# A change to a kernel

A Trainium2 kernel in raw Bass. Each change is traced through the code before it is run; then its result is given, and at the end why.

## The inputs

From the reference program:

~~~python
kernel_name = 'mk_gnn_preln_d2_gnn_r32_623a99'
~~~

The reference program's inputs, by name, type and shape:

~~~text
x: float32 [3125, 64]
src: int32 [103125]
dst: int32 [103125]
edge_attr_64: float32 [103125, 64]
edge_weight: float32 [103125]
L0_gnn_We1: float32 [192, 64]
L0_gnn_be1: float32 [64]
L0_gnn_We2: float32 [64, 64]
L0_gnn_be2: float32 [64]
L0_gnn_We3: float32 [64, 64]
L0_gnn_be3: float32 [64]
L0_gnn_Wn1: float32 [128, 64]
L0_gnn_bn1: float32 [64]
L0_gnn_Wn2: float32 [64, 64]
L0_gnn_bn2: float32 [64]
L0_gnn_Wn3: float32 [64, 64]
L0_gnn_bn3: float32 [64]
L1_gnn_var_u: float32 [64, 8]
L1_gnn_var_c: float32 [8]
L1_gnn_var_w: float32 [8, 64, 64]
L1_gnn_var_b: float32 [64]
~~~

## The kernel

This version passes the check below. Parts that the changes do not touch are left out, as marked.

~~~python
from contextlib import ExitStack
import concourse.bass as bass
from concourse import mybir
F32 = mybir.dt.float32
I32 = mybir.dt.int32
BF16 = mybir.dt.bfloat16
ALU = mybir.AluOpType
ACT = mybir.ActivationFunctionType
AX_X = mybir.AxisListType.X
N = 3125
E = 103125
D = 64
M = 8
P = 125
NB = N // P
NT = E // P
TG = 3
NG = NT // TG
GE = TG * P
PAIRS = NG // 2
TRASH = N
LANES = 128
ROWS = N + 2 * P
IC = 75
NIC = NT // IC
DC = D + 1
# ... lines 27 to 32 stand in the diff
WP = WG * PARTS
ROUND = 1.5 * 2.0 ** 23
CB = 4
NCH = -(-NB // CB)
CW = CB * P
OB = 7
NOC = -(-NB // OB)
# ... lines 40 to 43 left out
HW = HV + 2 * LL
def chunk_blocks(c):
    return range(c * CB, min(NB, c * CB + CB))
def chunk_cols(c):
    return c * CW, min(N, c * CW + CW)
def out_blocks(c):
    return c * OB, min(NB, c * OB + OB)
def build_gnn(nc, a, out):
# ... lines 52 to 54 left out
    tB3 = nc.dram_tensor("table_dst_parts", (N * PARTS, D), BF16, kind="Internal").ap()
    tU3 = nc.dram_tensor("table_logit_src_parts", (N * PARTS, M), BF16, kind="Internal").ap()
# ... lines 57 to 62 left out
    tK = nc.dram_tensor("keys", (E + LL,), I32, kind="Internal").ap()
    sum0 = [nc.dram_tensor(f"sum0_{q}", (ROWS, DC), F32, kind="Internal").ap() for q in range(TG)]
    sum1 = [nc.dram_tensor(f"sum1_{q}", (ROWS, D), F32, kind="Internal").ap() for q in range(TG)]
    with ExitStack() as ctx:
        def sb(name, shape, dt=F32):
            return ctx.enter_context(nc.sbuf_tensor(name, shape, dt))
        def sem(name):
            return ctx.enter_context(nc.semaphore(name))
        bank = [ctx.enter_context(nc.psum_tensor(f"bank{k}", [128, 512], F32)) for k in range(8)]
# ... lines 72 to 80 left out
        wn1a = sb("wn1a", [D, D])
        wn2 = sb("wn2", [DC, D])
        wn3 = sb("wn3", [DC, D])
        w_z = sb("w_z", [DC, M, D])
        w_u = sb("w_u", [DC, 2 * M])
        vb = sb("vb", [P, D])
# ... lines 87 to 92 stand in the diff
        src_i = sb("src_i", [P, NT + RB * TG], I32)
        dst_i = sb("dst_i", [P, NT + RB * TG], I32)
        src_f = sb("src_f", [P, NT])
        dst_f = sb("dst_f", [P, NT])
        wgt = sb("wgt", [P, NT])
        key_back = sb("key_back", [P, NT])
# ... lines 99 to 101 left out
        first_of = sb("first_of", [1, NG], I32)
        span = sb("span", [P, 4])
        flag = sb("flag", [1, 8])
        flag_i = sb("flag_i", [1, 2], I32)
        deg = sb("deg", [P, 2, NB])
        deg_up = sb("deg_up", [P, 2, NB])
        upto = sb("upto", [P, 3])
        start_i = sb("start_i", [LANES, NB], I32)
        key_own = sb("key_own", [P, NT])
        HK = sb("HK", [P, RB, TG, LL], I32)
# ... lines 112 to 118 stand in the diff
        hT = sb("hT", [DC, N])
        sT = sb("sT", [DC, N])
        nT2 = sb("nT2", [DC, N])
        ab = sb("ab", [P, 2, NB, D])
        smf = sb("sm", [LANES, NB * HW])
        urow = sb("urow", [P, NB, M])
        tab_a, tab_b = ab[:, 0], ab[:, 1]
        abf = ab[:].rearrange("p h b f -> p (h b f)")
        sq = tab_a
        sT_of = sT[:].rearrange("c (p b) -> c b p", b=NB)
# ... lines 129 to 134 stand in the diff
        rows = smf[:].rearrange("p (b f) -> p b f", b=NB)
        lists = rows[:, :, HV:HW]
        hv = rows[0:P, :, 0:HV]
        X = sb("X", [128, RB, TG, 2 * D])
        XT = sb("XT", [128, RB, GE])
        H1 = sb("H1", [DC, RB, GE])
        H2 = sb("H2", [P, RB, TG, DC])
        KBT = sb("KBT", [WP, RB, GE], I32)
        OD = sb("OD", [WP, GE])
        one_col = sb("one_col", [WP, 1])
        OT = sb("OT", [WP, RB, GE], BF16)
        BW = sb("BW", [WP, RB, D], BF16)
        OE = sb("OE", [P, RB, TG, WG])
        slot_s = sb("slot_s", [LANES, RB, TG], I32)
        G = sb("G", [LANES, RB, TG, HW])
# ... lines 150 to 153 left out
        R = sb("R", [DC, M, RB, WG])
        L = sb("L", [P, RB, TG, M])
        EX = sb("EX", [P, RB, TG, M])
# ... lines 157 to 161 left out
        slot_d = sb("slot_d", [P, 2, TG], I32)
        slot_c = sb("slot_c", [P, 2, TG], I32)
        Gf = G[0:P].rearrange("p j q f -> p (j q f)")
        KB = Gf[:, 0:2 * GE].bitcast(I32).rearrange("p (j e) -> p j e", j=2)
        S = Gf[:, 2 * GE:4 * GE].rearrange("p (j q e) -> p j q e", j=2, q=TG)
        SL = Gf[:, 4 * GE:5 * GE].rearrange("p (q e) -> p q e", q=TG)
        C = Gf[:, 5 * GE:5 * GE + 2 * TG * DC].rearrange("p (j q f) -> p j q f", j=2, q=TG)
# ... lines 169 to 173 left out
        zero = Zf[:, 0:(NB + 1) * DC].rearrange("p (b f) -> p b f", f=DC)
        key_w = Zf[0:IC, 0:2 * NIC * P].rearrange("p (c e t) -> p c e t", e=P, t=2)
        key_raw = found[0:IC].rearrange("p n t -> p (n t)")[:, 0:NIC * P].rearrange("p (c e) -> p c e", e=P)
        b_parts = G[0:P].rearrange("p j q f -> p (j q f)").bitcast(BF16)[:, 0:NB * PARTS * D].rearrange(
            "p (b k f) -> p b k f", k=PARTS, f=D)
        u_parts = sb("u_parts", [P, NB, PARTS, M], BF16)
        u_rest = sb("u_rest", [P, NB, M])
        key_int = h[0:IC].rearrange("p b f -> p (b f)")[:, 0:NIC * P].bitcast(I32).rearrange("p (c e) -> p c e", e=P)
# ... lines 182 to 184 left out
        const_ready = sem("const_ready")
# ... lines 186 to 191 left out
        tA_out = sem("tA_out")
# ... lines 193 to 198 left out
        gat_a = [[sem(f"gather{l}_a{j}") for j in range((RB, 2)[l])] for l in range(2)]
# ... lines 200 to 204 left out
        sum_dve, sum_pe, sum_act = sem("sum_dve"), sem("sum_pe"), sem("sum_act")
        sum1_dve = sem("sum1_dve")
        sT_ready = sem("sT_ready")
        flag_ready = sem("flag_ready")
        proof_ready = sem("proof_ready")
        win_dve = sem("win_dve")
# ... lines 211 to 216 stand in the diff
        lists_in = sem("lists_in")
        yT_zero = sem("yT_zero")
        u_out, v_out, hv_out = sem("u_out"), sem("v_out"), sem("hv_out")
        b_split, b_out, u_split = sem("b_split"), sem("b_out"), sem("u_split")
        proof_dve, proof_pe = sem("proof_dve"), sem("proof_pe")
        x_load = [sem(f"x_load{j}") for j in range(RB)]
# ... lines 223 to 226 left out
        f_T, f_XT, f_OT, f_h1, f_H1, f_h2, f_H2, f_OE, f_seg, f_acc, f_same = (
# ... lines 228 to 232 left out
        u_Q, u_agg, u_R, u_y, u_acc = (sem(f"u_{n}") for n in ("Q", "agg", "R", "y", "acc"))
# ... lines 234 to 291 left out
        def over_groups(eng, body, depth=DEPTH):
            for s in range(2 * RB):
                body(s // RB, s % RB)
            with eng.Fori(2, TURNS) as t:
                for j in range(RB):
                    body(t, j)
            for s in range(TURNS * RB, NG + depth):
                body(s // RB, s % RB)
        def back(step, t, j, k):
            jk = (j - k) % RB
            tk = t + (j - k - jk) // RB
            if not isinstance(t, int) or 0 <= RB * tk + jk < NG:
                step(tk, jk)
        def over_pairs(eng, body, depth):
            for s in range(2 * RB):
                body(s // RB, s % RB, s // RB % 2)
            with eng.Fori(1, TURNS // 2) as i:
                for u in range(2):
                    for j in range(RB):
                        body(2 * i + u, j, u)
            for s in range(TURNS * RB, NG + depth):
                body(s // RB, s % RB, s // RB % 2)
        def back_pair(step, t, j, k, u):
            jk = (j - k) % RB
# ... lines 316 to 321 stand in the diff
                eng.wait_ge(counter, g + 1)
        def turns_done(eng, counter, t, j):
            if not isinstance(t, int) or t > 0:
                eng.wait_ge(counter, t)
        def load_flag(eng):
            eng.wait_ge(flag_ready, 1)
            return eng.value_load(flag_i[0:1, 0:1], min_val=0, max_val=1)
# ... lines 329 to 333 left out
        CONSTS = 18
# ... lines 335 to 338 left out
        def _(sp):
            sp.dma_start(x[:], a["x"].rearrange(nodes, p=P)).then_inc(x_in, 16)
            sp.dma_start(rawi[:, 0], a["src"].rearrange("(c q p) -> q c p", q=IC, p=P)).then_inc(idx_in, 16)
# ... lines 342 to 344 left out
            loads = [
# ... lines 346 to 348 left out
                (w_ab[D:DC, 0:D], a["L0_gnn_be1"].unsqueeze(0)),
                (w2[0:D, :], a["L0_gnn_We2"]), (w2[D:DC, :], a["L0_gnn_be2"].unsqueeze(0)),
                (w3[0:D, :], a["L0_gnn_We3"]), (w3[D:DC, :], a["L0_gnn_be3"].unsqueeze(0)),
                (wn1h[0:D, :], a["L0_gnn_Wn1"][0:D, :]), (wn1h[D:DC, :], a["L0_gnn_bn1"].unsqueeze(0)),
                (wn1a[:], a["L0_gnn_Wn1"][D:2 * D, :]),
                (wn2[0:D, :], a["L0_gnn_Wn2"]), (wn2[D:DC, :], a["L0_gnn_bn2"].unsqueeze(0)),
                (wn3[0:D, :], a["L0_gnn_Wn3"]), (wn3[D:DC, :], a["L0_gnn_bn3"].unsqueeze(0)),
                (w_z[0:D], a["L1_gnn_var_w"].rearrange("m c d -> c m d")),
                (w_u[0:D, M:2 * M], a["L1_gnn_var_u"]), (w_u[D:DC, M:2 * M], a["L1_gnn_var_c"].unsqueeze(0)),
                (vb[:], a["L1_gnn_var_b"].partition_broadcast(P)),
            ]
            sp.wait_ge(pool_memset, 1)
            for dst, src in loads:
                sp.dma_start(dst, src).then_inc(weights_in, 16)
            done_act(sp, TABLES[-1])
            sp.dma_start(tA.rearrange(nodes, p=P), tab_a).then_inc(tA_out, 16)
            flag_ = load_flag(sp)
            with sp.If(flag_):
                def edges0w(t, j):
                    g = RB * t + j
                    done(sp, f_T, t, j, RB)
                    sp.dma_start(X[0:P, j, :, 0:D], edge_in[bass.ds(g * GE, GE), :].rearrange("(q p) f -> p q f", p=P)
# ... lines 371 to 373 left out
                    sp.dma_start(KBT[:, j, :], a["dst"][bass.ds(g * GE, GE)].partition_broadcast(WP)
                                 ).then_inc(kbt_load[0][j], 16)
                def tables0w(t, j):
                    g = RB * t + j
                    done(sp, f_same, t, j, RB)
                    sp.sem_inc(sp_go, 1)
                    keys = tK[bass.ds(g * GE + 1, GE + LL - 1)]
                    sp.dma_start(HK[:, j], bass.AP(keys.tensor, keys.offset, [[1, P], [P, TG], [1, LL]])
                                 ).then_inc(hk_load[j], 16)
                    done(sp, f_h1, t, j, RB)
# ... lines 384 to 393 stand in the diff
                sp.dma_start(tB3.rearrange("(p b k) f -> p b (k f)", p=P, k=PARTS),
                             b_parts.rearrange("p b k f -> p b (k f)")).then_inc(b_out, 16)
                sp.wait_ge(b_out, 16)
                sp.wait_ge(next_out, 32)
                over_groups(sp, lambda t, j: back(rows0w, t, j, 0))
            with sp.Else():
# ... lines 400 to 403 left out
                def rows0(i, j):
# ... lines 405 to 407 left out
                    sp.dma_start(X[0:P, j, :, 0:D], edge_in[bass.ds(g * GE, GE), :].rearrange("(q p) f -> p q f", p=P)
                                 ).then_inc(rows_in[0][j], 16)
                    sp.dma_start(KB[:, j, :], a["dst"][bass.ds(g * GE, GE)].partition_broadcast(P)
# ... lines 411 to 421 left out
            sp.wait_ge(lists_in, 16 * NB)
            for half, chunks in HALVES:
                b0, b1 = blocks_in(chunks)
                done_dve(sp, ("u", half))
                sp.dma_start(tH.rearrange(nodes, p=P)[:, b0:b1, :], rows[0:P, b0:b1, :]).then_inc(hv_out, 16)
            sp.wait_ge(u_split, 2 * PARTS - 1)
            sp.dma_start(tU3.rearrange("(p b k) m -> p b (k m)", p=P, k=PARTS),
                         u_parts[:].rearrange("p b k m -> p b (k m)")).then_inc(u_out, 16)
            def rows1w(t, j):
# ... lines 431 to 433 left out
                sp.dma_start(KBT[:, j, :], a["dst"][bass.ds(g * GE, GE)].partition_broadcast(WP)
# ... lines 435 to 437 left out
                first = sp.value_load(first_of[0:1, bass.ds(g, 1)], min_val=0, max_val=N - WG)
                sp.dma_start(UW[:, j, :], tU3[bass.ds(first * PARTS, WP), :]).then_inc(uw_load[j], 16)
# ... lines 440 to 444 left out
            with sp.Else():
# ... lines 446 to 450 left out
                for b in range(NB):
                    sp.wait_ge(z_act, b + 1)
                    sp.dma_start(tZrow.rearrange(nodes, p=P)[:, b, :], zrow[:, b % 2, :]).then_inc(z_out[b % 2], 16)
                def rows1(i, j):
                    g = 2 * i + j
                    sp.wait_ge(dve_g[1], g * DVE1 + D1_S)
                    sp.dma_start(KB[:, j, :], a["src"][bass.ds(g * GE, GE)].partition_broadcast(P)
# ... lines 458 to 466 left out
            for c in range(NOC):
                b0, b1 = out_blocks(c)
                sp.wait_ge(y_ready, c + 1)
                sp.dma_start(out.rearrange(nodes, p=P)[:, b0:b1, :], h[:, b0:b1, :]).then_inc(y_out, 16)
            sp.wait_ge(y_out, 16 * NOC)
        @block.gpsimd
        def _(pool):
            pool.memset(w_ab[:], 0.0)
            pool.memset(w_u[:], 0.0).then_inc(pool_memset, 1)
            pool.memset(ident[:], 0.0).then_inc(const_ready, 1)
            pool.wait_ge(const_ready, 1)
            pool.affine_select(out=ident[:], in_=ident[:], compare_op=ALU.not_equal, fill=1.0, base=0,
                               pattern=[[-1, 128]], channel_multiplier=1).then_inc(const_ready, 1)
            pool.wait_ge(const_ready, 2)
            pool.memset(tri[:], 1.0).then_inc(const_ready, 1)
            pool.wait_ge(const_ready, 3)
            pool.affine_select(out=tri[:], in_=tri[:], compare_op=ALU.is_gt, fill=0.0, base=0,
                               pattern=[[-1, P]], channel_multiplier=1).then_inc(const_ready, 1)
            pool.iota(trash[:], [[0, 1]], base=TRASH, channel_multiplier=1,
                      allow_small_or_imprecise_dtypes=True).then_inc(const_ready, 1)
            pool.iota(part[:], [[0, 1]], base=0, channel_multiplier=1,
# ... lines 488 to 504 stand in the diff
            def gathers1w(t, j):
                done(pool, slots_ready[1], t, j)
                pool.sem_inc(pool_go, 1)
                for q in range(TG):
                    pool.indirect_dma_start(G[:, j, q, :], None, tH,
                                            bass.IndirectOffsetOnAxis(ap=slot_s[:, j, q:q + 1], axis=0)
                                            ).then_inc(g_gather[j], 16)
            def gathers(l, i, j):
# ... lines 513 to 515 left out
                for q in range(TG):
                    to_a = X[0:P, j, q, D:2 * D] if l == 0 else U[:, j, q, :]
                    to_b = Y[:, j, q, :] if l == 0 else Z[:, j, q, :]
                    pool.indirect_dma_start(to_a, None, tA if l == 0 else tU,
                                            bass.IndirectOffsetOnAxis(ap=slot_s[0:P, j, q:q + 1], axis=0)
                                            ).then_inc(gat_a[l][j], 16)
                    pool.indirect_dma_start(to_b, None, tB if l == 0 else tZrow,
                                            bass.IndirectOffsetOnAxis(ap=slot_d[:, j, q:q + 1], axis=0)
                                            ).then_inc(gat_b[l][j], 16)
                    if l == 1:
                        pool.indirect_dma_start(V[:, j, q, :], None, tV,
                                                bass.IndirectOffsetOnAxis(ap=slot_d[:, j, q:q + 1], axis=0)
                                                ).then_inc(gat_b[1][j], 16)
            def scatters(l, i, j):
# ... lines 530 to 535 left out
                for q in range(TG):
                    pool.indirect_dma_start((sum0, sum1)[l][q],
                                            bass.IndirectOffsetOnAxis(ap=slot_c[:, j, q:q + 1], axis=0),
# ... lines 539 to 548 left out
            pool.wait_ge(tA_out, 16)
# ... lines 550 to 562 left out
            for b in range(NB):
                pool.indirect_dma_start(lists[:, b, :], None, tE1,
                                        bass.IndirectOffsetOnAxis(ap=start_i[:, b:b + 1], axis=0)
# ... lines 566 to 573 left out
            with pool.Else():
# ... lines 575 to 578 left out
                for k in range(2):
                    pool.wait_ge(z_out[k], 16 * len(range(k, NB, 2)))
                by_pairs(1)
        @block.scalar
        def _(act):
# ... lines 584 to 587 left out
            def slots(l, i, j):
                g = 2 * i + j
                act.copy(slot_s[0:P, j, :], src_i[:, bass.ds(g * TG, TG)])
                act.copy(slot_d[:, j, :], dst_i[:, bass.ds(g * TG, TG)]).then_inc((slots_ready[0], slots_g)[l], 1)
# ... lines 592 to 597 left out
            act.wait_ge(const_ready, CONSTS)
# ... lines 599 to 609 left out
            def group0(i, j):
                g = 2 * i + j
                act.wait_ge(pe_g[0], (g + 2) * PE0 + P0_T)
                act.copy(XT[:, j, :], bank[j % 2][:, 0:GE]).then_inc(act_g[0], 1)
                slots(0, i + 1, j)
                act.wait_ge(pe_g[0], (g + 2) * PE0 + P0_H1)
                act.activation(H1[0:D, j, :], bank[2 + j % 2][0:D, 0:GE], ACT.Relu).then_inc(act_g[0], 1)
# ... lines 617 to 619 left out
            act.wait_ge(const_ready, CONSTS)
# ... lines 621 to 623 left out
            def edge_keys():
                act.wait_ge(keys_ready, 1)
                act.copy(key_int, key_raw).then_inc(keys_split, 1)
                act.wait_ge(keys_split, 1)
                act.dma_start(tK[0:E].rearrange("(c q p) -> q c p", q=IC, p=P), key_int).then_inc(next_out, 16)
                act.dma_start(tK[E:].unsqueeze(0), no_key_i[:]).then_inc(next_out, 16)
                act.copy(key_w[:, :, :, 0], key_raw)
                act.copy(key_w[:, :, :, 1], raw[:, 2]).then_inc(keys_split, 1)
                act.wait_ge(keys_split, 2)
                act.dma_start(tE[0:2 * E].rearrange("(c q p t) -> q c p t", q=IC, p=P, t=2), key_w
                              ).then_inc(keys_out, 16)
                act.dma_start(tE[2 * E:].unsqueeze(0), no_key[:]).then_inc(keys_out, 16)
            def slots_w(l, t, j):
                act.copy(slot_s[0:P, j, :], src_i[:, bass.ds((RB * t + j) * TG, TG)]).then_inc(slots_ready[l], 1)
            def turned_w(t, j):
                done(act, f_T, t, j)
                done(act, f_h1, t, j, RB)
                act.copy(XT[:, j, :], bank[j % 2][:, 0:GE]).then_inc(f_XT, 1)
                slots_w(0, t + 1, j)
            def hidden1_w(t, j):
                done(act, f_h1, t, j)
                done(act, f_h2, t, j, RB)
                act.activation(H1[0:D, j, :], bank[2 + j % 2][0:D, 0:GE], ACT.Relu).then_inc(f_H1, 1)
# ... lines 647 to 675 left out
            def hidden(s, to, from_, c):
                lo, hi = chunk_cols(c)
                done_pe(act, (s, c))
                act.activation(to[0:D, lo:hi], bank[from_ + c % 2][0:D, 0:hi - lo], ACT.Relu).then_inc(act_step, 1)
# ... lines 680 to 696 left out
            def exps_w(t, j):
                done(act, u_L, t, j)
                for q in range(TG):
                    last = act.activation(EX[:, j, q], L[:, j, q], ACT.Exp, bias=most[:, j, q:q + 1], scale=1.0)
                last.then_inc(u_EX, 1)
# ... lines 702 to 743 left out
        def _(dve):
            def step(ins):
                ins.then_inc(dve_step, 1)
            windows = [0]
            def win(ins):
                windows[0] += 1
                ins.then_inc(win_dve, 1)
# ... lines 751 to 792 left out
            dve.wait_ge(const_ready, 7)
# ... lines 794 to 813 left out
            with dve.If(flag_):
                of_b = tab_b
                done_act(dve, TABLES[-1])
                for k in range(PARTS):
                    dve.tensor_copy(b_parts[:, :, k, :], of_b).then_inc(b_split, 1)
                    if k < PARTS - 1:
                        dve.wait_ge(b_split, k + 1)
                        win(dve.tensor_tensor(of_b, of_b, b_parts[:, :, k, :], ALU.subtract))
            with dve.Else():
                dve.sem_inc(win_dve, PARTS - 1)
            dve.wait_ge(const_ready, 2)
# ... lines 825 to 835 left out
            dve.wait_ge(const_ready, CONSTS)
            def equal_rows(l, i, j, keys):
                g = 2 * i + j
                base, s = (g + 2) * (DVE0, DVE1)[l], dve_g[l]
                kf = keys[:, bass.ds(g * TG, TG)]
                dve.wait_ge(rows_in[l][j], (i + 1) * (32, 16)[l])
                dve.wait_ge(pe_g[l], (g + 1) * (PE0, PE1)[l])
                dve.tensor_tensor(S[:, j], KB[:, j, :].rearrange("p (q f) -> p q f", q=TG),
                                  kf.unsqueeze(2).to_broadcast([P, TG, P]), ALU.is_equal).then_inc(s, 1)
                dve.wait_ge(s, base + D0_S)
                dve.tensor_tensor(SL[:], S[:, j], tri[:].unsqueeze(1).to_broadcast([P, TG, P]),
                                  ALU.mult).then_inc(s, 1)
                dve.wait_ge(s, base + D0_SL)
                dve.tensor_reduce(dd[:, 0], SL[:], AX_X, ALU.add).then_inc(s, 1)
                dve.wait_ge(s, base + D0_CNT)
                dve.tensor_scalar(dd[:, 1], dd[:, 0], 1.0, None, ALU.min).then_inc(s, 1)
                dve.tensor_scalar(dd[:, 2], kf, -1.0, trash[:, 0:1], ALU.mult, ALU.add).then_inc(s, 1)
                dve.wait_ge(s, base + D0_OFF)
                dve.tensor_tensor(dd[:, 3], dd[:, 1], dd[:, 2], ALU.mult).then_inc(s, 1)
                dve.wait_ge(s, base + D0_MUL)
                dve.wait_ge(retired[l], TG * g)
                dve.tensor_tensor(slot_c[:, j, :], dd[:, 3], kf, ALU.add).then_inc(s, 1)
            def group0(i, j):
                g = 2 * i + j
                base = (g + 2) * DVE0
                equal_rows(0, i, j, dst_f)
                dve.wait_ge(gat_a[0][j], (i + 1) * 16 * TG)
                dve.wait_ge(gat_b[0][j], (i + 1) * 16 * TG)
                dve.tensor_tensor(X[0:P, j, :, D:2 * D], X[0:P, j, :, D:2 * D], Y[:, j], ALU.add).then_inc(dve_g[0], 1)
# ... lines 865 to 867 left out
            def window_t(t, j):
                dve.wait_ge(kbt_load[0][j], (t + 1) * 16)
                done(dve, f_h1, t, j, RB)
                dve.tensor_scalar(OT[:, j, :], KBT[:, j, :], base_p[:, bass.ds(RB * t + j, 1)], None,
                                  ALU.is_equal).then_inc(f_OT, 1)
            def window_e(t, j):
                done(dve, f_seg, t, j, RB)
                dve.tensor_tensor(OE[:, j], iota_g[:].unsqueeze(1).to_broadcast([P, TG, WG]),
                                  rel_g[:, bass.ds((RB * t + j) * TG, TG)].unsqueeze(2).to_broadcast([P, TG, WG]),
                                  ALU.is_equal).then_inc(f_OE, 1)
            def add_window(t, j):
                done(dve, f_seg, t, j)
                done(dve, f_acc, t, j, 1)
                first = dve.value_load(first_of[0:1, bass.ds(RB * t + j, 1)], min_val=0, max_val=N - WG)
                to = sT[:, bass.ds(first, WG)]
                dve.tensor_tensor(to, to, bank[6 + j % 2][0:DC, 0:WG], ALU.add).then_inc(f_acc, 1)
            def same_next(t, j):
                dve.wait_ge(hk_load[j], (t + 1) * 16)
                for q in range(TG):
                    last = dve.tensor_scalar(same[:, j % 2, q, :], HK[:, j, q, :],
                                             key_own[:, bass.ds((RB * t + j) * TG + q, 1)], None, ALU.is_equal)
                last.then_inc(f_same, 1)
# ... lines 890 to 900 stand in the diff
                over_groups(dve, body0w)
                dve.wait_ge(f_acc, NG)
                dve.sem_inc(sT_ready, 1)
            with dve.Else():
                with dve.Fori(0, PAIRS) as i:
                    group0(i, 0)
# ... lines 907 to 913 left out
            def on_deg(ins):
                degs[0] += 1
                ins.then_inc(deg_dve, 1)
                dve.wait_ge(deg_dve, degs[0])
            dve.wait_ge(deg_in, 16)
            on_deg(dve.tensor_reduce(proof[:, 2:3], deg[:, 0, :], AX_X, ALU.max))
            on_deg(dve.tensor_scalar(proof[:, 1:2], proof[:, 2:3], float(LL), None, ALU.is_gt))
            on_deg(dve.tensor_reduce(proof[:, 3:4], pairs[:], AX_X, ALU.add))
# ... lines 922 to 926 left out
            while k < NB:
                on_deg(dve.tensor_copy(deg_up[:, 1 - from_, NB - k:], deg_up[:, from_, NB - k:]))
                on_deg(dve.tensor_tensor(deg_up[:, 1 - from_, 0:NB - k], deg_up[:, from_, 0:NB - k],
# ... lines 930 to 932 left out
            on_deg(dve.tensor_reduce(upto[:, 0:2], bank[7][0:P, NB:3 * NB].rearrange("p (k b) -> p k b", k=2), AX_X,
                                     ALU.add))
            on_deg(dve.tensor_tensor(upto[:, 2:3], upto[:, 1:2], upto[:, 0:1], ALU.subtract))
# ... lines 936 to 938 left out
            logits_of = bank[6][0:P, 0:NB * 2 * M].rearrange("p (b m) -> p b m", m=2 * M)
            def copy_logits(half, b0, b1):
                done_pe(dve, ("u", half))
                step(dve.tensor_copy(hv[:, b0:b1, D:HV], logits_of[:, b0:b1, 0:M]))
                step(dve.tensor_copy(urow[:, b0:b1, :], logits_of[:, b0:b1, M:2 * M]))
            for half, chunks in HALVES:
                b0, b1 = blocks_in(chunks)
# ... lines 946 to 953 left out
                layer_norm(half, b0, b1, hv[:, b0:b1, 0:D])
            copy_logits('"', b0, b1)
            def group1(i, j):
                g = 2 * i + j
                base, s = (g + 2) * DVE1, dve_g[1]
                equal_rows(1, i, j, src_f)
                dve.wait_ge(gat_a[1][j], (i + 1) * 16 * TG)
                dve.wait_ge(gat_b[1][j], (i + 1) * 32 * TG)
                dve.tensor_tensor(L[:, j], U[:, j], V[:, j], ALU.add).then_inc(s, 1)
                dve.wait_ge(s, base + D1_LOG)
                dve.tensor_reduce(r4[:, 0], L[:, j], AX_X, ALU.max).then_inc(s, 1)
                dve.wait_ge(s, base + D1_MAX)
                dve.tensor_tensor(L[:, j], L[:, j], r4[:, 0].unsqueeze(2).to_broadcast([P, TG, M]),
                                  ALU.subtract).then_inc(s, 1)
                dve.wait_ge(act_g[1], (g + 2) * ACT1 + A1_EXP)
                dve.tensor_reduce(r4[:, 1], EX[:, j], AX_X, ALU.add).then_inc(s, 1)
                dve.wait_ge(s, base + D1_SUM)
                dve.reciprocal(r4[:, 2], r4[:, 1]).then_inc(s, 1)
                dve.wait_ge(s, base + D1_REC)
                dve.tensor_tensor(r4[:, 3], r4[:, 2], wgt[:, bass.ds(g * TG, TG)], ALU.mult).then_inc(s, 1)
                dve.wait_ge(s, base + D1_QS)
                dve.tensor_tensor(EX[:, j], EX[:, j], r4[:, 3].unsqueeze(2).to_broadcast([P, TG, M]),
                                  ALU.mult).then_inc(s, 1)
                dve.wait_ge(s, base + D1_QW)
                for q in range(TG):
                    zq = Z[:, j, q, 0:M * D].rearrange("p (m f) -> p m f", m=M)
                    last = dve.tensor_tensor(zq, zq, EX[:, j, q].unsqueeze(2).to_broadcast([P, M, D]), ALU.mult)
                last.then_inc(s, 1)
# ... lines 982 to 984 left out
            def split_u(ins, n):
                ins.then_inc(u_split, 1)
# ... lines 987 to 997 left out
            def reverse_edges(t, j):
                dve.wait_ge(g_gather[j], (t + 1) * 16 * TG)
                dve.tensor_tensor(EQW[:, :, 0, :], g_list[:, j, :, :, 0],
                                  edge_cols(key_back, t, j).unsqueeze(2).to_broadcast([P, TG, LL]),
                                  ALU.is_equal).then_inc(u_EQ, 1)
# ... lines 1003 to 1013 left out
            def logits_max(t, j):
                done(dve, u_log, t, j)
                dve.tensor_reduce(most[:, j], L[:, j], AX_X, ALU.max, negate=True).then_inc(u_L, 1)
            def exp_sums(t, j):
                done(dve, u_EX, t, j)
                dve.tensor_reduce(r4[:, 1], EX[:, j], AX_X, ALU.add).then_inc(u_sum, 1)
# ... lines 1020 to 1029 left out
            def window_places(t, j):
                dve.tensor_tensor(OE[:, j], iota_g[:].unsqueeze(1).to_broadcast([P, TG, WG]),
                                  edge_cols(rel_g, t, j).unsqueeze(2).to_broadcast([P, TG, WG]),
                                  ALU.is_equal).then_inc(u_OH, 1)
            def window_weights(t, j):
# ... lines 1035 to 1037 left out
                dve.tensor_tensor(Q[:, j % 2], OE[:, j].unsqueeze(2).to_broadcast([P, TG, M, WG]),
                                  EX[:, j].unsqueeze(3).to_broadcast([P, TG, M, WG]), ALU.mult).then_inc(u_Q, 1)
# ... lines 1040 to 1042 left out
            def add_outputs(t, j, u):
                dve.wait_ge(u_y, t + 1)
                done(dve, u_acc, t, j, 1)
                to = yT[:, bass.ds(place["at"], WG)]
                dve.tensor_tensor(to, to, bank[6 + u][0:D, j * WG:(j + 1) * WG], ALU.add).then_inc(u_acc, 1)
            proofs = [0]
            def on_proof(ins):
                proofs[0] += 1
                ins.then_inc(proof_dve, 1)
# ... lines 1052 to 1081 left out
            with dve.If(proof_):
                for c in range(NOC):
                    b0, b1 = out_blocks(c)
                    dve.wait_ge(y_pe, c + 1)
                    dve.tensor_tensor(h[:, b0:b1, :], x[:, b0:b1, :], bank[1 + c][0:P, 0:(b1 - b0) * D].rearrange(
# ... lines 1087 to 1101 left out
        def _(pe):
            def turn_nodes(name, chunks, of):
                for c in chunks:
                    if c >= 2:
                        done_act(pe, (name, c - 2))
                    for n, b in enumerate(chunk_blocks(c)):
                        last = pe.transpose(bank[c % 2][0:D, n * P:(n + 1) * P], of[:, b, 0:D], ident[0:P, 0:P])
                    last.then_inc(pe_step, 1)
            pe.wait_ge(const_ready, 2)
            done_dve(pe, "rawf")
            for k in range(6):
                what, half = k // 2, k % 2
                for n, c in enumerate(range(0, 6) if half == 0 else range(6, NIC)):
                    last = pe.transpose(bank[2 + k][0:P, n * IC:(n + 1) * IC], raw[:, what, c, :], ident[0:IC, 0:IC])
                last.then_inc(pe_step, 1)
# ... lines 1117 to 1121 left out
            pe.wait_ge(const_ready, CONSTS)
            pe.wait_ge(weights_in, 16 * WL)
            done_act(pe, ("hT", NCH - 1))
            for c in range(NCH):
# ... lines 1126 to 1130 left out
                for n, b in enumerate(chunk_blocks(c)):
                    last = pe.matmul(bank[c % 2][0:P, n * 2 * D:(n + 1) * 2 * D], hT[:, b * P:(b + 1) * P], w_ab[:],
                                     start=True, stop=True)
                last.then_inc(pe_step, 1)
# ... lines 1135 to 1141 left out
            def group0(i, j):
# ... lines 1143 to 1145 left out
                for q in range(TG):
                    last = pe.transpose(bank[j % 2][:, q * P:(q + 1) * P], X[0:P, j, q, :], ident[0:P, 0:P])
                last.then_inc(pe_g[0], 1)
                pe.wait_ge(act_g[0], (g + 2) * ACT0 + A0_XT)
                pe.matmul(bank[2 + j % 2][0:D, 0:GE], w_ex[:], XT[:, j, :], start=True, stop=True).then_inc(pe_g[0], 1)
                pe.wait_ge(act_g[0], (g + 2) * ACT0 + A0_H1)
                for q in range(TG):
                    last = pe.matmul(bank[4 + j % 2][0:P, q * D:(q + 1) * D], H1[:, j, q * P:(q + 1) * P], w2[:],
                                     start=True, stop=True)
                last.then_inc(pe_g[0], 1)
                pe.wait_ge(act_g[0], (g + 2) * ACT0 + A0_H2)
                for q in range(TG):
# ... lines 1158 to 1176 stand in the diff
                pe.matmul(bank[2 + j % 2][0:D, 0:GE], w_ex[:], XT[:, j, :], start=True, stop=False)
                pe.matmul(bank[2 + j % 2][0:D, 0:GE], BW[:, j, :], OT[:, j, :], start=False, stop=True
# ... lines 1179 to 1185 stand in the diff
                                     start=True, stop=True)
# ... lines 1187 to 1204 stand in the diff
            with pe.Else():
                with pe.Fori(0, PAIRS) as i:
                    group0(i, 0)
                    group0(i, 1)
                group0(PAIRS, 0)
                pe.wait_ge(sum_dve, 2)
                for c in range(NCH):
                    if c >= 2:
                        pe.wait_ge(sum_act, c - 1)
                    for n, b in enumerate(chunk_blocks(c)):
                        last = pe.transpose(bank[c % 2][0:DC, n * P:(n + 1) * P], sm[0:P, 0, b, :], ident[0:P, 0:P])
                    last.then_inc(sum_pe, 1)
            def degree_sums():
                pe.wait_ge(deg_in, 16)
                pe.matmul(bank[7][0:P, NB:2 * NB], tri[:], deg[:, 0, :], start=True, stop=True)
                pe.matmul(bank[7][0:P, 2 * NB:3 * NB], ones[:], deg[:, 0, :], start=True, stop=True
                          ).then_inc(deg_pe, 1)
            pe.wait_ge(sT_ready, 1)
            for k in range(NCH + 2):
# ... lines 1224 to 1240 left out
                if k >= 2:
# ... lines 1242 to 1245 left out
                    for n, b in enumerate(chunk_blocks(c)):
                        last = pe.matmul(bank[4 + c % 2][0:P, n * D:(n + 1) * D], nT2[:, b * P:(b + 1) * P], wn3[:],
                                         start=True, stop=True)
                    last.then_inc(pe_step, 1)
            for half, chunks in HALVES:
# ... lines 1251 to 1253 left out
                for b in range(*blocks_in(chunks)):
                    last = pe.matmul(bank[6][0:P, b * 2 * M:(b + 1) * 2 * M], hT[:, b * P:(b + 1) * P], w_u[:],
                                     start=True, stop=True)
                last.then_inc(pe_step, 1)
            def group1(i, j):
                g = 2 * i + j
                pe.wait_ge(dve_g[1], (g + 2) * DVE1 + D1_Z)
                for q in range(TG):
                    for m in range(M):
                        last = pe.matmul(bank[6 + j % 2][0:P, q * D:(q + 1) * D], S[:, j, q, :],
                                         Z[:, j, q, m * D:(m + 1) * D], start=(m == 0), stop=(m == M - 1))
                last.then_inc(pe_g[1], 1)
            def logits_w(t, j):
# ... lines 1267 to 1269 left out
                for q in range(TG):
                    last = pe.matmul(bank[4 + j % 2][0:P, q * M:(q + 1) * M], OT[:, j, q * P:(q + 1) * P],
                                     UW[:, j, :], start=True, stop=True)
                last.then_inc(u_U, 1)
            def aggregate_w(t, j):
                done(pe, u_Q, t, j)
                done(pe, u_R, t, j, 2)
                for q in range(TG):
                    last = pe.matmul(bank[2 + j % 2][0:D, 0:WM], G[0:P, j, q, 0:D],
                                     Q[:, j % 2, q].rearrange("p m n -> p (m n)"), start=(q == 0), stop=(q == TG - 1))
                last.then_inc(u_agg, 1)
            def outputs_w(t, j, u):
# ... lines 1282 to 1286 left out
                for m in range(M):
                    last = pe.matmul(bank[6 + u][0:D, 0:RB * WG], w_z[:, m, :], R[:, m].rearrange("c j n -> c (j n)"),
                                     start=(m == 0), stop=(m == M - 1))
                last.then_inc(u_y, 1)
# ... lines 1291 to 1298 left out
            with pe.If(proof_):
                for c in range(NOC):
                    b0, b1 = out_blocks(c)
                    for b in range(b0, b1):
                        last = pe.transpose(bank[1 + c][0:P, (b - b0) * D:(b - b0 + 1) * D], yT_of[:, b, :],
                                            ident[0:D, 0:D])
                    last.then_inc(y_pe, 1)
            with pe.Else():
                for b in range(NB):
                    if b >= 2:
                        pe.wait_ge(z_act, b - 1)
                    pe.matmul(bank[2 + b % 2][0:P, :], hT[0:D, b * P:(b + 1) * P],
                              w_z[0:D].rearrange("c m d -> c (m d)"), start=True, stop=True).then_inc(z_pe, 1)
# ... lines 1312 to 1333 left out
~~~

## The check

Each version is built for the chip and then run in the instruction-level simulator with its race detector on. The run must end, and the outputs must be finite and agree with the reference within bounds. A version can fail by a data race, a semaphore race, a deadlock, NaN or inf, wrong values, a read of memory that it has not written, or a refusal by the build. The simulator fills memory that was never written with NaN and refuses most reads of bytes that still belong to an earlier tile.

## Change 1, to the kernel above

~~~diff
--- before.py
+++ after.py
@@ -27,6 +27,10 @@
 ZC = M * D
 RB = 4
 TURNS = NG // RB
+PICK_J = 2
+PICK_Q = 2
+PICK_COL = 320
+PICK_HALF = 13
 WG = 16
 WM = WG * M
 PARTS = 3
@@ -87,6 +91,8 @@
         eps_col = sb("eps_col", [P, 1])
         iota_g = sb("iota_g", [P, WG])
         part = sb("part", [WP, 1])
+        node_id = sb("node_id", [P, NB])
+        senders = sb("senders", [P, P], I32)
         node_of = sb("node_of", [WP, 1])
         no_key = sb("no_key", [1, 2 * LL])
         no_key_i = sb("no_key_i", [1, LL], I32)
@@ -112,7 +118,6 @@
         same = sb("same", [P, 2, TG, LL], BF16)
         pairs = sb("pairs", [P, NT])
         proof = sb("proof", [P, 4])
-        filler = sb("filler", [128, 384], BF16)
         x = sb("x", [P, NB, D])
         h = sb("h", [P, NB, D])
         st = sb("st", [P, 4, NB])
@@ -129,6 +134,8 @@
         yT = sT[0:D, :]
         yT_of = yT.rearrange("c (p b) -> c b p", b=NB)
         sm = smf[:, 0:TG * NB * DC].rearrange("p (q b f) -> p q b f", q=TG, b=NB)
+        pick_in = smf[0:P, 0:2400].bitcast(BF16).rearrange("p (b k f) -> p b k f", k=PARTS, f=D)
+        pick = smf[0:P, 2400:2400 + NB * P // 2 + 1].bitcast(BF16)[:, 0:NB * P].rearrange("p (b e) -> p b e", e=P)
         raw = smf[0:IC, 0:3 * NIC * P].rearrange("p (k c e) -> p k c e", k=3, e=P)
         rawi = abf[0:IC, 0:2 * NIC * P].bitcast(I32).rearrange(
             "p (k c e) -> p k c e", k=2, e=P)
@@ -211,6 +218,8 @@
         win_pe = sem("win_pe")
         keys_ready, keys_split = sem("keys_ready"), sem("keys_split")
         keys_out, next_out = sem("keys_out"), sem("next_out")
+        a_split, senders_in = sem("a_split"), sem("senders_in")
+        f_pick, f_picked, f_rows = sem("f_pick"), sem("f_picked"), sem("f_rows")
         hk_load = [sem(f"hk_load{j}") for j in range(RB)]
         deg_in = sem("deg_in")
         deg_pe, deg_dve, start_ready = sem("deg_pe"), sem("deg_dve"), sem("start_ready")
@@ -316,6 +325,8 @@
             dt = (j - k - jk) // RB
             if not isinstance(t, int) or 0 <= RB * (t + dt) + jk < NG:
                 step(t + dt, jk, (u + dt) % 2)
+        def picked(t, j):
+            return j == PICK_J and (not isinstance(t, int) or t >= 2)
         def done(eng, counter, t, j, k=0):
             g = RB * t + j - k
             if not isinstance(t, int) or g >= 0:
@@ -384,10 +395,17 @@
                     sp.sem_inc(sp_go, 1)
                     first = sp.value_load(first_of[0:1, bass.ds(g, 1)], min_val=0, max_val=N - WG)
                     sp.dma_start(BW[:, j, :], tB3[bass.ds(first * PARTS, WP), :]).then_inc(bw_load[j], 16)
+                def senders0w(t):
+                    if not isinstance(t, int) or t >= 3:
+                        sp.wait_ge(f_pick, t - 2)
+                    first = (RB * t + PICK_J) * GE + PICK_Q * P
+                    sp.dma_start(senders[:], a["src"][bass.ds(first, P)].partition_broadcast(P)).then_inc(senders_in, 16)
                 def rows0w(t, j):
                     if not (isinstance(t, int) and t == 0):
                         edges0w(t, j)
                     tables0w(t, j)
+                    if j == RB - 1 and not (isinstance(t, int) and not 1 <= t < TURNS):
+                        senders0w(t + 1)
                 for j in range(RB):
                     edges0w(0, j)
                 sp.wait_ge(b_split, PARTS)
@@ -488,17 +506,19 @@
                       allow_small_or_imprecise_dtypes=True).then_inc(const_ready, 1)
             pool.iota(iota_g[:], [[1, WG]], base=0, channel_multiplier=0,
                       allow_small_or_imprecise_dtypes=True).then_inc(const_ready, 1)
+            pool.iota(node_id[:], [[1, NB]], base=0, channel_multiplier=NB,
+                      allow_small_or_imprecise_dtypes=True).then_inc(const_ready, 1)
             for n, (what, value) in enumerate((
                     (slot_s[:], 0), (start_i[:], 0),
                     (hT[D:DC, :], 1.0), (H1[D:DC, :, :], 1.0), (H2[:, :, :, D:DC], 1.0),
                     (src_i[:, NT:], 0), (sT[:], 0.0), (nT2[D:DC, :], 1.0),
-                    (w_z[D:DC], 0.0), (R[:], 0.0), (filler[:], 1.0))):
-                pool.wait_ge(const_ready, CONSTS - 11 + n)
+                    (w_z[D:DC], 0.0), (R[:], 0.0))):
+                pool.wait_ge(const_ready, CONSTS - 10 + n)
                 pool.memset(what, value).then_inc(const_ready, 1)
             def gathers0w(t, j):
                 done(pool, slots_ready[0], t, j)
                 pool.sem_inc(pool_go, 1)
-                for q in range(TG):
+                for q in range(PICK_Q if picked(t, j) else TG):
                     pool.indirect_dma_start(X[:, j, q, D:2 * D], None, tA,
                                             bass.IndirectOffsetOnAxis(ap=slot_s[:, j, q:q + 1], axis=0)
                                             ).then_inc(gat_a[0][j], 16)
@@ -890,11 +910,48 @@
             def count_same(t, j):
                 done(dve, f_same, t, j)
                 dve.tensor_reduce(pairs[:, bass.ds((RB * t + j) * TG, TG)], same[:, j % 2], AX_X, ALU.add)
+            def split_a(ins):
+                ins.then_inc(a_split, 1)
+            def parts_of_a(t, j):
+                if isinstance(t, int) and t == 0 and j == 0:
+                    dve.wait_ge(tA_out, 16)
+                    dve.wait_ge(keys_split, 2)
+                    split_a(dve.tensor_copy(pick_in[:, :, 0, :], tab_a))
+                if isinstance(t, int) and t == 0 and j == 1:
+                    dve.wait_ge(a_split, 1)
+                    split_a(dve.tensor_tensor(tab_a, tab_a, pick_in[:, :, 0, :], ALU.subtract))
+                if isinstance(t, int) and t == 0 and j == 2:
+                    dve.wait_ge(a_split, 2)
+                    split_a(dve.tensor_copy(pick_in[:, :, 1, :], tab_a))
+                if isinstance(t, int) and t == 0 and j == 3:
+                    dve.wait_ge(a_split, 3)
+                    split_a(dve.tensor_tensor(tab_a, tab_a, pick_in[:, :, 1, :], ALU.subtract))
+                if isinstance(t, int) and t == 1 and j == 0:
+                    dve.wait_ge(a_split, 4)
+                    split_a(dve.tensor_copy(pick_in[:, :, 2, :], tab_a))
+            def pick_places(t, b0, b1):
+                dve.wait_ge(senders_in, (t - 1) * 16)
+                ins = dve.tensor_tensor(pick[:, b0:b1, :], senders[:].unsqueeze(1).to_broadcast([P, b1 - b0, P]),
+                                        node_id[:, b0:b1].unsqueeze(2).to_broadcast([P, b1 - b0, P]), ALU.is_equal)
+                if b1 == NB:
+                    ins.then_inc(f_pick, 1)
+            def picked_rows(t):
+                dve.wait_ge(f_picked, t - 1)
+                dve.tensor_reduce(X[0:P, PICK_J, PICK_Q, D:2 * D], bank[7][0:P, PICK_COL:PICK_COL + PARTS * D].rearrange(
+                    "p (k f) -> p f k", k=PARTS), AX_X, ALU.add).then_inc(f_rows, 1)
             def body0w(t, j):
                 back(window_t, t, j, 0)
                 back(same_next, t, j, 2)
                 back(window_e, t, j, 2)
                 back(count_same, t, j, 2)
+                parts_of_a(t, j)
+                if j == 1 and picked(t, PICK_J) and not (isinstance(t, int) and t > TURNS):
+                    picked_rows(t)
+                if not (isinstance(t, int) and not 1 <= t < TURNS):
+                    if j == 2:
+                        pick_places(t + 1, 0, PICK_HALF)
+                    if j == 3:
+                        pick_places(t + 1, PICK_HALF, NB)
                 back(add_window, t, j, 3)
             flag_ = load_flag(dve)
             with dve.If(flag_):
@@ -1158,19 +1215,19 @@
                     last = pe.matmul(bank[6 + j % 2][0:P, q * DC:(q + 1) * DC], S[:, j, q, :], H2[:, j, q, :],
                                      start=True, stop=True)
                 last.then_inc(pe_g[0], 1)
-            def fill(to):
-                pe.matmul(to[:, 0:384], filler[:, 0:128], filler[:], start=True, stop=True)
             def turn_w(t, j):
                 done(pe, f_XT, t, j, 2)
-                fill(bank[j % 2])
                 pe.wait_ge(x_load[j], (t + 1) * 16)
-                pe.wait_ge(gat_a[0][j], (t + 1) * 16 * TG)
+                if picked(t, j):
+                    pe.wait_ge(gat_a[0][j], 2 * 16 * TG + (t - 1) * 16 * PICK_Q)
+                    pe.wait_ge(f_rows, t - 1)
+                else:
+                    pe.wait_ge(gat_a[0][j], (t + 1) * 16 * TG)
                 for q in range(TG):
                     last = pe.transpose(bank[j % 2][:, q * P:(q + 1) * P], X[0:P, j, q, :], ident[0:P, 0:P])
                 last.then_inc(f_T, 1)
             def layer1_w(t, j):
                 done(pe, f_H1, t, j, 2)
-                fill(bank[2 + j % 2])
                 done(pe, f_OT, t, j)
                 pe.wait_ge(bw_load[j], (t + 1) * 16)
                 done(pe, f_XT, t, j)
@@ -1179,7 +1236,6 @@
                           ).then_inc(f_h1, 1)
             def layer2_w(t, j):
                 done(pe, f_H2, t, j, 2)
-                fill(bank[4 + j % 2])
                 done(pe, f_H1, t, j)
                 for q in range(TG):
                     last = pe.matmul(bank[4 + j % 2][0:P, q * D:(q + 1) * D], H1[:, j, q * P:(q + 1) * P], w2[:],
@@ -1187,18 +1243,26 @@
                 last.then_inc(f_h2, 1)
             def segment_w(t, j):
                 done(pe, f_acc, t, j, 2)
-                fill(bank[6 + j % 2])
                 done(pe, f_H2, t, j)
                 done(pe, f_OE, t, j)
                 for q in range(TG):
                     last = pe.matmul(bank[6 + j % 2][0:DC, 0:WG], H2[:, j, q, :], OE[:, j, q, :],
                                      start=(q == 0), stop=(q == TG - 1))
                 last.then_inc(f_seg, 1)
+            def pick_rows(t):
+                pe.wait_ge(a_split, 2 * PARTS - 1)
+                pe.wait_ge(f_pick, t - 1)
+                for b in range(NB):
+                    last = pe.matmul(bank[7][0:P, PICK_COL:PICK_COL + PARTS * D], pick[:, b, :],
+                                     pick_in[:, b].rearrange("p k f -> p (k f)"), start=(b == 0), stop=(b == NB - 1))
+                last.then_inc(f_picked, 1)
             def body0w(t, j):
                 back(turn_w, t, j, 0)
                 back(layer1_w, t, j, 1)
                 back(layer2_w, t, j, 2)
                 back(segment_w, t, j, 3)
+                if j == 0 and picked(t, PICK_J) and not (isinstance(t, int) and t > TURNS):
+                    pick_rows(t)
             flag_ = load_flag(pe)
             with pe.If(flag_):
                 over_groups(pe, body0w)
~~~

### Trace

**Step 1. Hunks in order.**
- Constants: PICK_J=2, PICK_Q=2, PICK_COL=320, PICK_HALF=13.
- SBUF: adds `node_id` [125,25] F32 and `senders` [125,125] I32; drops `filler`.
- Views: `pick_in` and `pick` on `smf`, which `raw` also views.
- Semaphores: `a_split`, `senders_in`, `f_pick`, `f_picked`, `f_rows`.
- `picked(t, j)`: j is 2 and t is at least 2 or a loop variable.
- SP: `senders0w`, called at j=3.
- Pool: one more iota, one memset fewer, and two gathers instead of three for picked groups.
- DVE: `parts_of_a`, `pick_places`, `picked_rows`.
- PE: `fill` removed, `turn_w` waits changed, `pick_rows` added into bank 7, columns 320 to 511.

**Step 2. const_ready.** Seven increments stood before the memset loop: ident 2, tri 2, trash, part, iota_g. `node_id` is the eighth. The loop waits 8+n for n=0..9 and ends at 18, which equals `CONSTS`. Can DVE's wait for 7 be met without iota_g? The increments come from one engine. The Trainium skill (GPSIMD Engine Reference) has an instruction complete only when all eight cores have signalled, and each core takes instructions in turn, so the eighth cannot count before the seventh. The full 18 covers `node_id` before the DVE loop (`dve.wait_ge(const_ready, CONSTS)`).

**Step 3. Views and space.** `pick_in` takes 2400 fp32 columns, which is 4800 bf16 = 25·3·64. `pick` takes 1563 columns, which is 3126 bf16, of which 3125 = 25·125 are used. The end is column 3963, inside the 4875 that `sm` already uses. SBUF shrinks: 768 bytes go and 600 come.

Is `raw` still being read when `pick_in` is written? The last printed read is `act.copy(key_w[:, :, :, 1], raw[:, 2]).then_inc(keys_split, 1)`, and `parts_of_a` waits `keys_split` 2. The evacuation of the PE transposes of `raw` is left out. `lists` and `hv` overwrite `smf` only after the loops.

**Step 4. The split of tab_a.** `tab_a` goes out by DMA, and DVE waits `tA_out` 16 before subtracting in place. Five increments of `a_split` occur at (0,0), (0,1), (0,2), (0,3), (1,0), each step waiting for the one before. `pick_rows` waits 2·3−1=5. The bf16 parts number three, and the matmul sums 0/1 selections in fp32. That closes the precision question.

**Step 5. Counts.** TURNS=68, NG=275, so picked turns are 2..68, 67 in all, the last being group 274.
- SP calls `senders0w(t+1)` for t=1..67. The edge offset at t=68 is 274·375+250=103000, and 125 more reaches E exactly.
- For pick 3, SP waits `f_pick` 1, so one senders DMA is in flight at a time. DVE waits `senders_in` 16 for pick 2 and 1072 for pick 68.
- `f_pick`, `f_picked` and `f_rows` are each awaited at t−1: 1 for the first, 67 for the last.
- `turn_w(2,2)` awaits 96+32=128: two turns of 48 and one of 32. The call that drives `gathers0w` is left out; with offset zero the loop variable matches `picked`.

**Step 6. Deadlock?** DVE at (t,2) waits for senders t+1, which SP issues at the end of (t,3). Before that, SP needs `f_same` of (t−1,3), which DVE did at (t,1), and `f_h1` of (t−1,3), which PE does at (t,0). Its own `f_pick` wait asks for DVE's work at (t−1,3). PE at (t,2) waits `f_rows` from DVE at (t,1), which needs only PE's (t,0). No cycle appears.

**Step 7. Reuse of pick, X and senders.** `pick_places(t+1)` at (t,2) follows `picked_rows(t)` at (t,1), which waited for `f_picked`, so PE has finished reading `pick`. X[:,2,2] is written after `f_picked`, which follows `turn_w(t−1,2)` on PE. The q=2 gather of turn 1 was awaited by `turn_w(1,2)`. These close.

Operands: the bf16 stationary is [125,125] and the moving operand 192 columns, so columns 320+192=512 fit one bank. The int32 against fp32 `is_equal` has SBUF inputs both starting at partition 0. The reduce has a single PSUM input.

**Step 8. Accumulation bits in bank 7.** Segment groups for odd j use bank[7][0:65, 0:16], and picks use columns 320 to 511. A start flag clears bits for the whole bank, but PE issues each group unbroken, three matmuls and then 25, so neither loses a partial sum. Data is kept.

**Step 9. Can two engines be in bank 7 at once?** At PE (t,0) the order is `turn_w`, `layer1_w`, `layer2_w`, `back(segment_w, t, j, 3)`, then `pick_rows(t)`. For t=2 the segment is (1,1), group 5, bank 6+1=7. It increments `f_seg` to 6.

DVE at (2,0) ends with `back(add_window, t, j, 3)`, also group 5: it waits `f_seg` 6 and reads `bank[6 + j % 2][0:DC, 0:WG]`, bank 7, partitions 0 to 64. PE goes straight to `pick_rows(2)`, whose waits are `a_split` 5 (DVE at (1,0)) and `f_pick` 1 (DVE at (1,3)). Both precede the DVE read. Nothing waits for `f_acc` 6 before the 25 matmuls write bank 7, partitions 0 to 124.

The segment's own wait, `done(pe, f_acc, t, j, 2)`, covers group 3 only. So the read of group 5's window and the pick's writes are unordered and start from the same event. Middle trip t=30: segment group 117, bank 7, the same. Last, t=68: group 269, the same.

The columns are disjoint, but the bank and quadrants 0 to 2 are shared. The Trainium skill (PSUM page) states that a TensorE write and a VectorE read in one bank and quadrant collide even at disjoint columns, and that ordering must go by bank.

**Step 10. The reverse side.** `picked_rows(t)` reads bank 7 at (t,1) while PE's segment there is (t−1,2) in bank 6. The next bank 7 segment, at (t,2), follows `turn_w(t,2)`'s `f_rows` wait. That side is ordered.

**Step 11. The removed fills.** Each stood after a wait that remains, and its columns were overwritten by start=True work. No printed line still names `filler`.

**Step 12. Weighing.** Counts, values and waits agree. The one fault is the unordered pair in bank 7 between `add_window(t−1,1)` and `pick_rows(t)`, met at t=2 and every turn after. The bytes are disjoint, so only a check by bank reports it; that leaves some chance of a pass. The forecast is a PSUM bank conflict.

Verdict before the run: it fails with a data race (chance of passing: 36 in 100).

### Result

The version failed with a data race.

~~~text
PsumBankConflict: PSUM bank conflict (core 0): DVE READ(bank7) and the earlier PE WRITE(bank7) both use PSUM bank 7, partitions 0-31, and nothing orders them: the earlier instruction is PE instruction #193 and engine DVE is only synchronized with PE instructions through #169.
Prior Instruction I-5349 :  PE Matmult out=[dt.float32@bank7_set+320:[[512, 125], [1, 192]]] in=[dt.bfloat16@sm_set+4416:[[10000, 125], [1, 192]], dt.bfloat16@sm_set+7675:[[10000, 125], [1, 125]]] start_tensor_calc=False stop_tensor_calc=False tile_size=(128, 128) tile_position=(0, 0) 
Current Instruction I-3177 : DVE TensorTensor out=[dt.float32@sT_set:R[DVE_tmp_3180][[3125, 65], [1, 16]]] in=[dt.float32@sT_set:R[DVE_tmp_3180][[3125, 65], [1, 16]], dt.float32@bank7_set:[[512, 65], [1, 16]]] op=AluOpType.add  update:S[f_acc]++1
~~~

## Trying a fix

Step 9 found it: PE Matmult #193 writes bank 7 from column 320 (`pick_rows`), while DVE's TensorTensor is `add_window`, ordered only through PE #169. `pick_rows(t)` must wait for group 4t-3's `f_acc`, count 4t-2; waiting there leaves the segments untouched.

~~~diff
--- before.py
+++ after.py
@@ -1252,4 +1252,5 @@
             def pick_rows(t):
                 pe.wait_ge(a_split, 2 * PARTS - 1)
+                done(pe, f_acc, t, 0, 3)
                 pe.wait_ge(f_pick, t - 1)
                 for b in range(NB):
~~~

At t=2 the wait asks for 6, at t=68 for 270: the last bank 7 window is then added before the pick writes. DVE needs only the segment that PE issued just before, so no cycle arises. `f_rows` already orders the next odd segment. A later fault hidden by this stop, in `picked_rows` or the left-out driver of the gathers, is the remaining risk, and looks small. Chance of passing: 86 in 100.

The patched version passed the check.

The pass confirms that the added `f_acc` wait suffices in the simulator; the patched version was not run on a chip. It cures the fault: bank 7 and every pick stay, and the pick now waits for that window's add, and so for the DVE work queued ahead of it. No other printed place needs mending. "DVE needs only the segment" is false: earlier in the same turn, DVE also waits on SP's `kbt_load` and `hk_load`; on the printed lines neither load waits for this pick.

## Why change 1 failed

The PSUM page decides the case: a TensorE write and a VectorE read in one bank and quadrant at the same time raise an error and mostly spoil the read, even at disjoint columns. So a run on a chip can go wrong too. Before the change the loop's PE writers of bank 7 were segments and their fills, and from group 3 on each waited through `done(pe, f_acc, t, j, 2)` for that bank's previous read.

The trace in hindsight. Step 9 decided it, with the bank, the segment and the missing wait. Step 11 is false in "its columns were overwritten by start=True work": a fill wrote 384 columns, while the transposes and layer 1 cover 375, layer 2 192 and the segment 16. No printed line reads the remainder before writing it, so nothing follows from it. Step 6's "needs only PE's (t,0)" leaves out SP's `kbt_load` and `hk_load`, which DVE also awaits at (t,1) before `picked_rows`; no cycle comes of it. These numbers recount correctly: 67 picks, 128, 1072, 103000, 117, 269. Step 3 leaves the evacuation of `raw` open and step 5 the caller of `gathers0w`, both on left-out lines. The patched version's pass settles both for the simulator only.

To carry over. When a new matmul group is placed in free columns of a PSUM bank that a loop already uses, check by bank and quadrant that its writes are ordered after the other engine's last access there, and the next writer after the new reader.
